# A change to a kernel

A Trainium2 kernel in Tile for eight cores. Each change is traced through the code before it is run; then its result is given, and at the end why.

## The inputs

From the reference program:

~~~python
kernel_name = 'mk_audio_tower_d1_tok_audfeat512_r4_164f15'
~~~

The reference program's inputs, by name, type and shape, before any split over the cores:

~~~text
x: bfloat16 [64, 512, 128]
L0_tok_W0: bfloat16 [128, 1024]
L0_tok_b0: bfloat16 [128]
L0_tok_pos0: bfloat16 [1, 127, 128]
L0_tok_W1: bfloat16 [128, 2048]
L0_tok_b1: bfloat16 [128]
L0_tok_pos1: bfloat16 [1, 63, 128]
L0_tok_W2: bfloat16 [128, 4096]
L0_tok_b2: bfloat16 [128]
L0_tok_pos2: bfloat16 [1, 31, 128]
L0_tok_scale_emb: bfloat16 [3, 128]
L0_attn_W_qkv: bfloat16 [128, 1536]
L0_attn_W_out: bfloat16 [512, 128]
L0_attn_b_out: bfloat16 [128]
L0_ffn_gate_w: bfloat16 [8, 128]
L0_ffn_gate_b: bfloat16 [8]
L0_ffn_sw1: bfloat16 [2, 512, 128]
L0_ffn_sb1: bfloat16 [2, 512]
L0_ffn_sw2: bfloat16 [2, 128, 512]
L0_ffn_sb2: bfloat16 [2, 128]
L0_ffn_rw1: bfloat16 [8, 512, 128]
L0_ffn_rb1: bfloat16 [8, 512]
L0_ffn_rw2: bfloat16 [8, 128, 512]
L0_ffn_rb2: bfloat16 [8, 128]
~~~

## The kernel

This version passes the check below.

~~~python
import numpy as np
import concourse.tile as tile
from concourse import mybir, bass
AX = ("core_a", "core_b", "hbm")
BF = mybir.dt.bfloat16
F32 = mybir.dt.float32
H16 = mybir.dt.float16
ALU = mybir.AluOpType
ACT = mybir.ActivationFunctionType
X = mybir.AxisListType.X
NT = 221
G = 4
GC = 2 * NT
SEG = [(0, 127, 4, 8), (127, 63, 8, 16), (190, 31, 16, 32)]
def input_shard_spec():
    return {"x": (AX, None, None)}
def kernel(tc, ins, outs):
    nc = tc.nc
    out = outs[0]
    PS = bass.MemoryType.PSUM
    from contextlib import ExitStack
    es = ExitStack()
    with es:
        cp = es.enter_context(tc.tile_pool(name="const", bufs=1))
        wk = es.enter_context(tc.tile_pool(name="work", bufs=2))
        zp = es.enter_context(tc.tile_pool(name="zp", bufs=4, space=PS))
        mp = es.enter_context(tc.tile_pool(name="mp", bufs=3, space=PS))
        rp = es.enter_context(tc.tile_pool(name="rp", bufs=1, space=PS))
        ident = nc.inline_tensor(np.eye(128, dtype=np.float32), name="ident_np")
        idb = cp.tile([128, 128], BF, name="idb")
        nc.gpsimd.dma_start(idb[:], ident[:])
        idh = cp.tile([128, 128], H16, name="idh")
        nc.vector.tensor_copy(idh[:], idb[:])
        mhalf = cp.tile([128, 4], F32, name="mhalf")
        nc.vector.memset(mhalf[:], -0.5)
        ones1 = cp.tile([1, 128], BF, name="ones1")
        nc.vector.memset(ones1[:], 1.0)
        xT = cp.tile([128, 1, 4096], BF, name="xT")
        WT = [cp.tile([128, 8 * 2 ** i, 128], BF, name=f"WT{i}") for i in range(3)]
        xf = ins["x"].rearrange("b t f -> (b t) f")
        nc.sync.dma_start_transpose(xT[:, :, 0:2048], xf[0:2048, :])
        for i in range(3):
            nc.sync.dma_start_transpose(WT[i][:], ins[f"L0_tok_W{i}"][:, :])
        xv = xT[:].rearrange("p o (b t) -> p (o b) t", t=512)
        posT = cp.tile([128, NT], F32, name="posT")
        for i, (o, n, s, T) in enumerate(SEG):
            pt = cp.tile([128, 128], BF, name=f"pt{i}")
            nc.gpsimd.dma_start(pt[:n, :], ins[f"L0_tok_pos{i}"][0, :, :])
            bs = cp.tile([128, 2], BF, name=f"bs{i}")
            nc.gpsimd.dma_start(bs[:, 0:1], ins[f"L0_tok_b{i}"][:].rearrange("(d o) -> d o", o=1))
            nc.gpsimd.dma_start(bs[:, 1:2], ins["L0_tok_scale_emb"][i, :].rearrange("(d o) -> d o", o=1))
            ps = mp.tile([128, 512], BF, name="mm")
            nc.tensor.transpose(ps[:, :n], pt[:n, :], idb[:n, :n])
            bsum = wk.tile([128, 1], F32, name="bsum")
            nc.vector.tensor_tensor(bsum[:], bs[:, 0:1], bs[:, 1:2], op=ALU.add)
            nc.vector.tensor_scalar(posT[:, o:o + n], ps[:, :n], bsum[:], None, op0=ALU.add)
        wqkv = cp.tile([128, 1536], BF, name="wqkv")
        nc.gpsimd.dma_start(wqkv[:], ins["L0_attn_W_qkv"][:, :])
        hT = cp.tile([128, 8, 256], H16, name="hT")
        nc.vector.memset(hT[:, :, NT:], 0.0)
        hTok = cp.tile([128, 8, 2, 128], H16, name="hTok")
        h2 = cp.tile([128, 8, 2, 128], F32, name="h2")
        fin = cp.tile([128, 8, 256], BF, name="fin")
        W1T = cp.tile([128, 10, 512], BF, name="W1T")
        W2T = cp.tile([128, 4, 10, 128], BF, name="W2T")
        b1T = cp.tile([128, 40], F32, name="b1T")
        gwT = cp.tile([128, 8], BF, name="gwT")
        gb = cp.tile([128, 8], BF, name="gb")
        sb2 = cp.tile([2, 128], BF, name="sb2")
        ones2 = cp.tile([2, 128], BF, name="ones2")
        rb2 = cp.tile([8, 128], BF, name="rb2")
        def load_ffn():
            nc.sync.dma_start_transpose(W1T[:, 0:2, :].rearrange("p e f -> p (e f)").unsqueeze(1), ins["L0_ffn_sw1"].rearrange("e f d -> (e f) d"))
            nc.sync.dma_start_transpose(W1T[:, 2:10, :].rearrange("p e f -> p (e f)").unsqueeze(1), ins["L0_ffn_rw1"].rearrange("e f d -> (e f) d"))
            nc.sync.dma_start_transpose(W2T[:, :, 0:2, :].rearrange("p c e d -> p c (e d)"), ins["L0_ffn_sw2"].rearrange("e d f -> (e d) f"))
            nc.sync.dma_start_transpose(W2T[:, :, 2:10, :].rearrange("p c e d -> p c (e d)"), ins["L0_ffn_rw2"].rearrange("e d f -> (e d) f"))
            b1n = cp.tile([40, 128], BF, name="b1n")
            nc.scalar.dma_start(b1n[0:8, :], ins["L0_ffn_sb1"].rearrange("e (c p) -> (e c) p", p=128))
            nc.scalar.dma_start(b1n[8:40, :], ins["L0_ffn_rb1"].rearrange("e (c p) -> (e c) p", p=128))
            ps = mp.tile([128, 512], BF, name="mm")
            nc.tensor.transpose(ps[:, :40], b1n[:], idb[:40, :40])
            nc.vector.tensor_copy(b1T[:], ps[:, :40])
            gwn = cp.tile([8, 128], BF, name="gwn")
            nc.scalar.dma_start(gwn[:], ins["L0_ffn_gate_w"][:, :])
            ps = mp.tile([128, 512], BF, name="mm")
            nc.tensor.transpose(ps[:, :8], gwn[:], idb[:8, :8])
            nc.vector.tensor_copy(gwT[:], ps[:, :8])
            nc.scalar.dma_start(gb[:], ins["L0_ffn_gate_b"].rearrange("(o d) -> o d", o=1).to_broadcast([128, 8]))
            nc.scalar.dma_start(sb2[:], ins["L0_ffn_sb2"][:, :])
            nc.vector.memset(ones2[:], 1.0)
            nc.scalar.dma_start(rb2[:], ins["L0_ffn_rb2"][:, :])
        def embed(H, step=4):
            for i, (o, n, s, T) in enumerate(SEG):
                ps = mp.tile([128, 512], F32, name="mm")
                for t in range(T):
                    nc.tensor.matmul(ps[:, :4 * n].rearrange("p (b n) -> p b n", b=4), WT[i][:, t, :],
                                     xv[:, 4 * H:4 * H + 4, t:t + s * (n - 1) + 1:s], start=t == 0, stop=t == T - 1)
                    if t % step == step - 1 and t < T - 1:
                        yield
                for g in range(2):
                    ov = hT[:, 4 * H + 2 * g:4 * H + 2 * g + 2, o:o + n]
                    iv = ps[:, 2 * g * n:2 * (g + 1) * n].rearrange("p (b n) -> p b n", b=2)
                    pv = posT[:, o:o + n].unsqueeze(1).to_broadcast([128, 2, n])
                    nc.vector.tensor_tensor(ov, iv, pv, op=ALU.add)
                yield
        def layernorm(src, dst, tag, n=4):
            st = wk.tile([128, 4, 6], F32, name="st" + tag)
            mv = wk.tile([128, 4, 2], F32, name="mv" + tag)
            for c in range(n):
                nc.vector.bn_stats(st[:, c, :], src[:, c, :])
            for c in range(n):
                nc.vector.bn_aggr(mv[:, c, :], st[:, c, :])
            rs = wk.tile([128, 4], F32, name="rs" + tag)
            nc.gpsimd.tensor_scalar(rs[:, :n], mv[:, :n, 1], 1e-5, None, op0=ALU.add)
            nc.gpsimd.tensor_tensor(rs[:, :n], rs[:, :n], mhalf[:, :n], op=ALU.pow)
            yield
            for c in range(n):
                nc.vector.tensor_scalar(dst[:, c, :], src[:, c, :], mv[:, c, 0:1], rs[:, c:c + 1], op0=ALU.subtract, op1=ALU.mult)
        def run(*gens):
            gens = [list_steps(x) for x in gens]
            pos = [0.0] * len(gens)
            live = [True] * len(gens)
            while any(live):
                k = min((i for i in range(len(gens)) if live[i]), key=lambda i: pos[i])
                try:
                    if len(gens[k]) > 2:
                        with tc.high_priority(offset=gens[k][2]):
                            next(gens[k][0])
                    else:
                        next(gens[k][0])
                    pos[k] += 1.0 / gens[k][1]
                except StopIteration:
                    live[k] = False
        def list_steps(x):
            return x
        def take(it, n):
            for _ in range(n):
                try:
                    yield next(it)
                except StopIteration:
                    return
        run((embed(0, 99), 3))
        wout = cp.tile([128, 4, 128], BF, name="wout")
        nc.gpsimd.dma_start(wout[:], ins["L0_attn_W_out"].rearrange("(c p) d -> p c d", p=128))
        bout = cp.tile([128, 128], BF, name="bout")
        nc.gpsimd.dma_start(bout[:], ins["L0_attn_b_out"].rearrange("(o d) -> o d", o=1).to_broadcast([128, 128]))
        NA = 4
        Abuf = [cp.tile([128, 8, 256], H16, name=f"A{i}") for i in range(NA)]
        for a in Abuf:
            nc.vector.memset(a[:], 0.0)
        k8 = np.arange(1, 9, dtype=np.float32)
        invk_np = nc.inline_tensor(np.tile(1.0 / k8, (128, 4)).astype(np.float32), name="invk_np")
        invk = cp.tile([128, 32], F32, name="invk")
        nc.gpsimd.dma_start(invk[:], invk_np[:])
        rst_np = nc.inline_tensor(np.tile((np.arange(8) != 0).astype(np.float32), (128, 4)), name="rst_np")
        rst = cp.tile([128, 32], F32, name="rst")
        nc.gpsimd.dma_start(rst[:], rst_np[:])
        def const(name, arr, dt):
            t = cp.tile(list(arr.shape), dt, name=name)
            src = nc.inline_tensor(np.ascontiguousarray(arr.astype(np.float32)), name=name + "_np")
            nc.gpsimd.dma_start(t[:], src[:])
            return t
        r128 = np.arange(128)
        tri = const("tri", r128[:, None] < r128[None, :], H16)
        iota16 = const("iota16", np.tile(np.arange(1, 17), (128, 1)), F32)
        hmask = const("hmask", -1.0 * (((r128[:, None] // 16) % 4) == (np.arange(256)[None, :] // 64)).reshape(128, 2, 128), F32)
        k16 = np.arange(16)
        invk16 = const("invk16", np.tile(1.0 / (k16 + 1), (128, 1)), F32)
        rst16 = const("rst16", np.tile(k16 != 0, (128, 1)), F32)
        ones128 = cp.tile([128, 128], H16, name="ones128")
        nc.vector.memset(ones128[:], 1.0)
        errA = cp.tile([128, 8, 16], F32, name="errA")
        errS = cp.tile([128, 8], F32, name="errS")
        c8b = [cp.tile([128, 2, 8, 8], F32, name=f"c8_{i}") for i in range(2)]
        ntb = [cp.tile([128, 2, 8], F32, name=f"nt_{i}") for i in range(2)]
        smb = [cp.tile([128, 2, 8], F32, name=f"sm8_{i}") for i in range(2)]
        Pzb = [cp.tile([128, 2, 4, 64], H16, name=f"Pz_{i}") for i in range(2)]
        for i in range(2):
            nc.gpsimd.memset(c8b[i][:], 0.0)
            nc.gpsimd.memset(ntb[i][:], -1.0)
            nc.gpsimd.memset(smb[i][:], 0.0)
            nc.gpsimd.memset(Pzb[i][:], 0.0)
        ebase = cp.tile([128, 32], F32, name="ebase")
        nc.gpsimd.memset(ebase[:], float(np.e))
        qkv = {}
        OTs = {}
        ATd = {}
        IM = (128, NT - 128)
        xnTs = {}
        lastT = [None]
        def tk(t, b0, nb):
            return t[:, b0:b0 + nb].rearrange("p b c d -> p (b c) d")
        def preA(g):
            hg = tk(hTok, 2 * g, 2)
            hTf = hT[:, 2 * g:2 * g + 2].rearrange("p b t -> p (b t)")
            if g == 0:
                pt = mp.tile([128, 512], H16, name="mm")
                for c in range(4):
                    nc.tensor.transpose(pt[:, c * 128:(c + 1) * 128], hTf[:, c * 128:(c + 1) * 128], idh[:])
                nc.scalar.copy(hg.rearrange("p c d -> p (c d)"), pt[:])
            else:
                nc.sync.dma_start_transpose(hg, hTf)
            yield
            xn = wk.tile([128, 4, 128], H16, name="xn")
            yield from layernorm(hg, xn[:], "1")
            nc.gpsimd.tensor_tensor(tk(h2, 2 * g, 2), hg, bout[:].unsqueeze(1).to_broadcast([128, 4, 128]), op=ALU.add)
            xnT = wk.tile([128, 512], H16, name="xnT")
            xnTs[g] = xnT
            if g == 0:
                pt = mp.tile([128, 512], H16, name="mm")
                for c in range(4):
                    nc.tensor.transpose(pt[:, c * 128:(c + 1) * 128], xn[:, c, :], idh[:])
                nc.scalar.copy(xnT[:], pt[:])
            else:
                for c in range(4):
                    lastT[0] = nc.sync.dma_start_transpose(xnT[:, c * 128:(c + 1) * 128].unsqueeze(1), xn[:, c, :])
            yield
        def preB(g):
            xnT = xnTs[g]
            qk = wk.tile([128, 8, GC], H16, name="qk")
            v = wk.tile([128, 2, 2, 512], H16, name="v")
            qkv[g] = (qk, v)
            work = [("q", c, 0) for c in (0, 4, 1, 5, 2, 6, 3, 7)] + [("v", b, jc) for b in range(2) for jc in range(2)]
            for i in range(0, 12, 2):
                for kind, c, jc in work[i:i + 2]:
                    ps = mp.tile([128, 512], F32, name="mm")
                    if kind == "q":
                        nc.tensor.matmul(ps[:, :GC].rearrange("p (b n) -> p b n", b=2), wqkv[:, c * 128:(c + 1) * 128], xnT[:].rearrange("p (b t) -> p b t", b=2)[:, :, :NT], start=True, stop=True)
                        nc.scalar.activation(qk[:, c, :], ps[:, :GC], ACT.Copy, scale=0.125 if c < 4 else 1.0)
                    else:
                        nc.tensor.matmul(ps[:IM[jc], :], xnT[:, c * 256 + jc * 128:c * 256 + jc * 128 + IM[jc]], wqkv[:, 1024:1536], start=True, stop=True)
                        nc.scalar.activation(v[:IM[jc], c, jc, :], ps[:IM[jc], :], ACT.Copy)
                yield
        def s1all():
            zs = {}
            def zmm(q):
                B, r = divmod(q, 4)
                it, quad = divmod(r, 2)
                g, b = divmod(B, 2)
                qk = qkv[g][0]
                im = IM[it]
                z = [zp.tile([128, 512], F32, name="z") for _ in range(2)]
                zs[q] = z
                for hp in range(2):
                    for par in range(2):
                        c = quad * 2 + hp
                        nc.tensor.matmul(z[par][:im, hp * NT:(hp + 1) * NT],
                                         qk[par * 64:par * 64 + 64, c, b * NT + it * 128:b * NT + it * 128 + im],
                                         qk[par * 64:par * 64 + 64, 4 + c, b * NT:(b + 1) * NT], start=True, stop=True)
            zmm(0)
            for q in range(32):
                B, r = divmod(q, 4)
                it, quad = divmod(r, 2)
                im = IM[it]
                A = Abuf[(2 * B + it) % NA]
                c8 = c8b[B % 2]
                nt = ntb[B % 2]
                sm8 = smb[B % 2]
                z = zs.pop(q)
                if q < 31:
                    zmm(q + 1)
                for par in range(2):
                    for hp in range(2):
                        nc.vector.max(c8[:im, it, quad * 4 + hp * 2 + par, :], z[par][:im, hp * NT:(hp + 1) * NT])
                    if par == 0:
                        yield
                q4 = slice(quad * 4, quad * 4 + 4)
                cs = wk.tile([128, 4, 8], F32, name="cs")
                csf = cs[:im].rearrange("p a b -> p (a b)")
                nc.vector.tensor_tensor_scan(csf, rst[:im], c8[:im, it, q4, :].rearrange("p a b -> p (a b)"), 0.0, op0=ALU.mult, op1=ALU.add)
                nc.vector.scalar_tensor_tensor(csf, csf, -1.0, invk[:im], op0=ALU.add, op1=ALU.mult)
                nc.vector.tensor_reduce(nt[:im, it, q4], cs[:im], axis=X, op=ALU.max, negate=True)
                yield
                for par in range(2):
                    for hp in range(2):
                        hh = quad * 4 + hp * 2 + par
                        nc.scalar.activation(A[:im, hh, :NT], z[par][:im, hp * NT:(hp + 1) * NT], ACT.Relu, bias=nt[:im, it, hh:hh + 1], accum_out=sm8[:im, it, hh:hh + 1])
                    if par == 0:
                        yield
                if quad == 1:
                    AT = wk.tile([128, 16, 128], H16, name="AT", bufs=4)
                    ir = 128 if it == 0 else 96
                    nc.sync.dma_start_transpose(AT[:, :, :ir], A[:ir].rearrange("p h j -> p (h j)"))
                    ATd.setdefault(B, []).append(AT)
                yield
        def s2(B):
            g, b = divmod(B, 2)
            qk, v = qkv[g]
            A2 = [Abuf[(2 * B + it) % NA] for it in range(2)]
            c8 = c8b[B % 2]
            nt = ntb[B % 2]
            Pz = Pzb[B % 2]
            fl = wk.tile([128, 2, 8], H16, name="fl")
            nc.vector.tensor_scalar(fl[:], smb[B % 2][:], 1.0001, None, op0=ALU.is_gt)
            pr_ = rp.tile([128, 512], F32, name="mm")
            nc.tensor.matmul(pr_[:, 0:8], tri[:], fl[:, 0, :], start=True, stop=True)
            nc.tensor.matmul(pr_[:, 8:16], tri[:], fl[:, 1, :], start=True, stop=False)
            nc.tensor.matmul(pr_[:, 8:16], ones128[:], fl[:, 0, :], start=False, stop=True)
            yield
            sid = errA[:, B]
            nc.vector.scalar_tensor_tensor(sid, pr_[:, 0:16], 1.0, fl[:].rearrange("p a b -> p (a b)"), op0=ALU.add, op1=ALU.mult)
            diag = Pz[:].rearrange("p i b x -> p (i b) x")
            dg = bass.AP(diag.tensor, diag.offset, [diag.ap[0], [64, 8], [48, 2], [1, 16]])
            Pc = wk.tile([128, 16, 16], H16, name="Pc")
            nc.vector.tensor_tensor(Pc[:], iota16[:].unsqueeze(1).to_broadcast([128, 16, 16]), sid.unsqueeze(2).to_broadcast([128, 16, 16]), op=ALU.is_equal)
            nc.gpsimd.tensor_copy(dg, Pc[:].rearrange("p (a b) x -> p a b x", b=2))
            yield
            pT = rp.tile([128, 512], H16, name="mm")
            for it in range(2):
                nc.tensor.transpose(pT[:, it * 128:(it + 1) * 128], Pc[:, it * 8:(it + 1) * 8, :].rearrange("p h x -> p (h x)"), idh[:])
            yield
            PT = wk.tile([128, 256], H16, name="PT")
            nc.scalar.copy(PT[:], pT[:, :256])
            R = rp.tile([128, 512], F32, name="mm")
            for it in range(2):
                for par in range(2):
                    for blk in range(4):
                        nc.tensor.matmul(R[blk * 32:blk * 32 + 32, :NT], Pz[:IM[it], it, blk, par * 32:par * 32 + 32], A2[it][:IM[it], blk * 2 + par, :NT],
                                         start=(it == 0 and par == 0), stop=(it == 1 and par == 1), skip_group_check=True, tile_position=(0, blk * 32))
            yield
            c16 = wk.tile([128, 16], F32, name="c16")
            z2 = wk.tile([128, NT], F32, name="z2")
            nc.vector.max(c16[:, 0:8], R[:, :NT])
            nc.vector.match_replace(z2[:], c16[:, 0:8], R[:, :NT], -1e30)
            nc.vector.max(c16[:, 8:16], z2[:])
            yield
            cs2 = wk.tile([128, 16], F32, name="cs2")
            nc.vector.tensor_tensor_scan(cs2[:], rst16[:], c16[:], 0.0, op0=ALU.mult, op1=ALU.add)
            nc.vector.scalar_tensor_tensor(cs2[:], cs2[:], -1.0, invk16[:], op0=ALU.add, op1=ALU.mult)
            delta = wk.tile([128, 1], F32, name="delta")
            nc.vector.tensor_reduce(delta[:], cs2[:], axis=X, op=ALU.max)
            nc.vector.tensor_scalar(delta[:], delta[:], 0.0, None, op0=ALU.max)
            nc.gpsimd.tensor_tensor(errS[:, B:B + 1], c16[:, 15:16], delta[:], op=ALU.subtract)
            Rm = wk.tile([128, 256], H16, name="Rm")
            nc.vector.tensor_scalar(Rm[:, :NT], R[:, :NT], delta[:], None, op0=ALU.min)
            yield
            pR = rp.tile([128, 512], H16, name="mm")
            for jc in range(2):
                nc.tensor.transpose(pR[:IM[jc], jc * 128:(jc + 1) * 128], Rm[:, jc * 128:jc * 128 + IM[jc]], idh[:])
            yield
            RT = wk.tile([128, 256], H16, name="RT")
            nc.scalar.copy(RT[:, :128], pR[:, :128])
            nc.scalar.copy(RT[:IM[1], 128:], pR[:IM[1], 128:256])
            yield
            pO = rp.tile([128, 512], F32, name="mm")
            for jc in range(2):
                for blk in range(4):
                    nc.tensor.matmul(pO[blk * 32:blk * 32 + 32, :128], RT[:IM[jc], jc * 128 + blk * 32:jc * 128 + blk * 32 + 32], v[:IM[jc], b, jc, blk * 128:(blk + 1) * 128],
                                     start=jc == 0, stop=jc == 1, skip_group_check=True, tile_position=(0, blk * 32))
            yield
            Oc = wk.tile([128, 2, 128], H16, name="Oc")
            nc.vector.tensor_tensor(Oc[:], pO[:, :128].unsqueeze(1).to_broadcast([128, 2, 128]), hmask[:], op=ALU.mult)
            yield
            ATs = ATd[B]
            OT = wk.tile([128, 4, NT], H16, name="OT")
            for p2 in range(2):
                ps = mp.tile([128, 512], F32, name="mm")
                for pp in range(2):
                    pr = p2 * 2 + pp
                    nc.tensor.matmul(ps[:, pp * NT:(pp + 1) * NT], Oc[p2 * 64:p2 * 64 + 64, pp, :], PT[p2 * 64:p2 * 64 + 64, :NT], start=True, stop=False, skip_group_check=True, tile_position=(p2 * 64, 0))
                    for it in range(2):
                        im = IM[it]
                        for jc in range(2):
                            jn = IM[jc]
                            for par in range(2):
                                h = pr * 2 + par
                                nc.tensor.matmul(ps[par * 64:par * 64 + 64, pp * NT + it * 128:pp * NT + it * 128 + im],
                                                 v[:jn, b, jc, h * 64:(h + 1) * 64], ATs[it][:jn, h * 2 + jc, :im],
                                                 start=False, stop=jc == 1, skip_group_check=True)
                yield
                nc.vector.tensor_copy(OT[:, p2 * 2:p2 * 2 + 2, :], ps[:, :2 * NT].rearrange("p (a n) -> p a n", a=2))
            ps = mp.tile([128, 512], F32, name="mm")
            outproj(ps, OT)
            yield
            for c in range(2):
                nc.vector.tensor_tensor(h2[:IM[c], B, c], ps[:IM[c], c * 128:(c + 1) * 128], h2[:IM[c], B, c], op=ALU.add)
        def outproj(ps, OT):
            for c in range(2):
                for k in range(4):
                    nc.tensor.matmul(ps[:IM[c], c * 128:(c + 1) * 128], OT[:, k, c * 128:c * 128 + IM[c]], wout[:, k, :], start=k == 0, stop=k == 3)
        heads = {}
        def head(key, src, nb):
            nC = 2 * nb
            xn = wk.tile([128, 4, 128], H16, name="xn2")
            yield from layernorm(src, xn[:], "2", nC)
            yield
            pt = mp.tile([128, 512], H16, name="mm")
            for c in range(nC):
                nc.tensor.transpose(pt[:, c * 128:(c + 1) * 128], xn[:, c, :], idh[:])
            yield
            xT2 = wk.tile([128, 512], H16, name="xT2")
            nc.vector.tensor_copy(xT2[:, :nC * 128], pt[:, :nC * 128])
            yield
            pg = mp.tile([128, 512], F32, name="mm")
            for c in range(nC):
                nc.tensor.matmul(pg[:, c * 8:(c + 1) * 8], xT2[:, c * 128:(c + 1) * 128], gwT[:], start=True, stop=True)
            yield
            lg = wk.tile([128, nC, 8], F32, name="lg" + str(nb))
            nc.vector.tensor_tensor(lg[:], pg[:, :nC * 8].rearrange("p (c e) -> p c e", e=8), gb[:].unsqueeze(1).to_broadcast([128, nC, 8]), op=ALU.add)
            m8 = wk.tile([128, nC, 8], F32, name="m8" + str(nb))
            for c in range(nC):
                nc.vector.max(m8[:, c, :], lg[:, c, :])
            ex = wk.tile([128, nC, 8], F32, name="ex" + str(nb))
            nc.vector.tensor_tensor(ex[:], lg[:], m8[:, :, 0:1].to_broadcast([128, nC, 8]), op=ALU.subtract)
            nc.scalar.activation(ex[:], ex[:], ACT.Tanh, scale=0.5)
            yield
            den = wk.tile([128, nC, 8], F32, name="den" + str(nb))
            nc.vector.tensor_scalar(den[:], ex[:], -1.0, 1.0, op0=ALU.mult, op1=ALU.add)
            nc.vector.reciprocal(den[:], den[:])
            nc.vector.scalar_tensor_tensor(ex[:], ex[:], 1.0, den[:], op0=ALU.add, op1=ALU.mult)
            sm = wk.tile([128, nC], F32, name="sm" + str(nb))
            nc.vector.tensor_reduce(sm[:], ex[:], axis=X, op=ALU.add)
            nc.vector.reciprocal(sm[:], sm[:])
            mk = wk.tile([128, nC, 8], F32, name="mk" + str(nb))
            nc.vector.tensor_tensor(mk[:], lg[:], m8[:, :, 1:2].to_broadcast([128, nC, 8]), op=ALU.is_ge)
            nc.vector.tensor_tensor(ex[:], ex[:], mk[:], op=ALU.mult)
            cwt = wk.tile([128, nC, 8], F32, name="cwt" + str(nb))
            nc.vector.tensor_tensor(cwt[:], ex[:], sm[:].unsqueeze(2).to_broadcast([128, nC, 8]), op=ALU.mult)
            cwb = wk.tile([128, nC, 8], BF, name="cwb" + str(nb))
            nc.vector.tensor_copy(cwb[:], cwt[:])
            yield
            pcw = mp.tile([128, 512], BF, name="mm")
            for c in range(nC):
                nc.tensor.transpose(pcw[:8, c * 128:(c + 1) * 128], cwb[:, c, :], idb[:])
            yield
            cwT = wk.tile([8, 512], BF, name="cwT")
            nc.vector.tensor_copy(cwT[:, :nC * 128], pcw[:8, :nC * 128])
            heads[key] = (xT2, cwt, cwT)
            yield
        def body(key, h2g, fing, nb, wide):
            xT2, cwt, cwT = heads[key]
            nC = 2 * nb
            xv2 = xT2[:, :nb * 256].rearrange("p (b t) -> p b t", b=nb)[:, :, :NT]
            acc = wk.tile([128, 4, 128], F32, name="acc")
            hrs = {}
            pend = []
            def w1(e, half):
                if half == 0:
                    hrs[e] = wk.tile([128, 4, GC], H16, name="hr", bufs=3)
                hr = hrs[e]
                for c in (2 * half, 2 * half + 1):
                    ps = (zp if wide[0] else mp).tile([128, 512], F32, name="z" if wide[0] else "mm")
                    nc.tensor.matmul(ps[:, :nb * NT].rearrange("p (b n) -> p b n", b=nb), W1T[:, e, c * 128:(c + 1) * 128], xv2, start=True, stop=True)
                    nc.scalar.activation(hr[:, c, :nb * NT], ps[:, :nb * NT], ACT.Gelu, bias=b1T[:, e * 4 + c:e * 4 + c + 1])
            def w2(ps, es_, cs):
                for c in cs:
                    cm = IM[c % 2]
                    o = ps[:cm, c * 128:(c + 1) * 128]
                    first = True
                    if es_[0] == 0:
                        nc.tensor.matmul(o, ones2[:, :cm], sb2[:], start=True, stop=False)
                        nc.tensor.matmul(o, cwT[:, c * 128:c * 128 + cm], rb2[:], start=False, stop=False)
                        first = False
                    for ee in es_:
                        for k in range(4):
                            nc.tensor.matmul(o, hrs[ee][:, k, c // 2 * NT + c % 2 * 128:c // 2 * NT + c % 2 * 128 + cm], W2T[:, k, ee, :], start=first, stop=(ee == es_[-1] and k == 3))
                            first = False
            def comb(ps, e):
                if e == 1:
                    pv = ps[:].rearrange("p (b c d) -> p b c d", c=2, d=128)
                    av = acc[:].rearrange("p (b c) d -> p b c d", c=2)
                    hv = h2g.rearrange("p (b c) d -> p b c d", c=2)
                    for c in range(2):
                        nc.vector.tensor_tensor(av[:IM[c], :nb, c], pv[:IM[c], :nb, c], hv[:IM[c], :, c], op=ALU.add)
                else:
                    for c in range(nC):
                        cm = IM[c % 2]
                        dst = acc[:cm, c, :] if e < 9 else fing[:cm, c // 2, c % 2 * 128:c % 2 * 128 + 128]
                        nc.vector.scalar_tensor_tensor(dst, ps[:cm, c * 128:(c + 1) * 128], cwt[:cm, c, e - 2:e - 1], acc[:cm, c, :], op0=ALU.mult, op1=ALU.add)
            ps = None
            for e in range(11):
                if ps is not None:
                    comb(ps, e - 2)
                    ps = None
                if e < 10:
                    w1(e, 0)
                    yield
                    w1(e, 1)
                if e >= 2:
                    ps = mp.tile([128, 512], F32, name="mm")
                    w2(ps, [0, 1] if e == 2 else [e - 1], range(nC))
                yield
            comb(ps, 9)
        nc.gpsimd.memset(fin[:, :, 128:], 0.0)
        run((preA(0), 3))
        run((preB(0), 7))
        nc.sync.dma_start_transpose(xT[:, :, 2048:], xf[2048:, :])
        E1 = embed(1)
        def drain(gen):
            for _ in gen:
                pass
        def slow():
            invf = wk.tile([128, 224], F32, name="invf", bufs=1)
            inv_np = nc.inline_tensor(np.tile(1.0 / np.arange(1, 225), (128, 1)).astype(np.float32), name="invf_np")
            nc.sync.dma_start(invf[:], inv_np[:])
            with tc.For_i(0, G, 1) as gi:
                hg = hTok[:, bass.ds(gi * 2, 2)].rearrange("p b c d -> p (b c) d")
                h2g = h2[:, bass.ds(gi * 2, 2)].rearrange("p b c d -> p (b c) d")
                fing = fin[:, bass.ds(gi * 2, 2)]
                xn = wk.tile([128, 4, 128], H16, name="xn")
                drain(layernorm(hg, xn[:], "1"))
                nc.gpsimd.tensor_tensor(h2g, hg, bout[:].unsqueeze(1).to_broadcast([128, 4, 128]), op=ALU.add)
                xnT = wk.tile([128, 512], H16, name="xnT")
                pt = mp.tile([128, 512], H16, name="mm")
                for c in range(4):
                    nc.tensor.transpose(pt[:, c * 128:(c + 1) * 128], xn[:, c, :], idh[:])
                nc.scalar.copy(xnT[:], pt[:])
                xnTs["s"] = xnT
                drain(preB("s"))
                qk, v = qkv["s"]
                for b in range(2):
                    OT = wk.tile([128, 4, NT], H16, name="OT")
                    ATs = []
                    for it in range(2):
                        im = IM[it]
                        zc = wk.tile([128, 8, 256], F32, name="zc", tag="every")
                        cf = wk.tile([128, 8, 256], F32, name="cf", tag="every")
                        def zquad(quad):
                            z = [zp.tile([128, 512], F32, name="z") for _ in range(2)]
                            for hp in range(2):
                                for par in range(2):
                                    c = quad * 2 + hp
                                    nc.tensor.matmul(z[par][:im, hp * NT:(hp + 1) * NT],
                                                     qk[par * 64:par * 64 + 64, c, b * NT + it * 128:b * NT + it * 128 + im],
                                                     qk[par * 64:par * 64 + 64, 4 + c, b * NT:(b + 1) * NT], start=True, stop=True)
                            return z
                        for quad in range(2):
                            z = zquad(quad)
                            for hp in range(2):
                                for par in range(2):
                                    nc.scalar.copy(zc[:im, quad * 4 + hp * 2 + par, :NT], z[par][:im, hp * NT:(hp + 1) * NT])
                        with tc.For_i(0, 28, 1) as r:
                            for h in range(8):
                                m = wk.tile([128, 8], F32, name="m8s")
                                nc.vector.max(m[:im], zc[:im, h, :NT])
                                nc.vector.match_replace(zc[:im, h, :NT], m[:im], zc[:im, h, :NT], -1e30)
                                nc.vector.tensor_copy(cf[:im, h, bass.ds(r * 8, 8)], m[:im])
                        ntf = wk.tile([128, 8], F32, name="ntf")
                        for h in range(8):
                            nc.vector.tensor_tensor_scan(cf[:im, h, :224], ones128[:im, 0:1].to_broadcast([im, 224]), cf[:im, h, :224], 0.0, op0=ALU.mult, op1=ALU.add)
                            nc.vector.scalar_tensor_tensor(cf[:im, h, :224], cf[:im, h, :224], -1.0, invf[:im], op0=ALU.add, op1=ALU.mult)
                        nc.vector.tensor_reduce(ntf[:im], cf[:im, :, :224], axis=X, op=ALU.max, negate=True)
                        A = Abuf[it]
                        for quad in range(2):
                            z = zquad(quad)
                            for h in range(4):
                                hh = quad * 4 + h
                                nc.scalar.activation(A[:im, hh, :NT], z[h % 2][:im, h // 2 * NT:(h // 2 + 1) * NT], ACT.Relu, bias=ntf[:im, hh:hh + 1])
                        AT = wk.tile([128, 16, 128], H16, name="AT", bufs=4)
                        ATs.append(AT)
                        for q in range(4):
                            pt = mp.tile([128, 512], H16, name="mm")
                            for j in range(4):
                                hj = q * 4 + j
                                nc.tensor.transpose(pt[:, j * 128:j * 128 + im], A[:im, hj // 2, hj % 2 * 128:hj % 2 * 128 + 128], idh[:im, :im])
                            nc.vector.tensor_copy(AT[:, q * 4:q * 4 + 4, :im], pt[:].rearrange("p (a i) -> p a i", a=4)[:, :, :im])
                    for p2 in range(2):
                        ps = mp.tile([128, 512], F32, name="mm")
                        for pp in range(2):
                            pr = p2 * 2 + pp
                            for it in range(2):
                                im = IM[it]
                                for jc in range(2):
                                    jn = IM[jc]
                                    for par in range(2):
                                        h = pr * 2 + par
                                        nc.tensor.matmul(ps[par * 64:par * 64 + 64, pp * NT + it * 128:pp * NT + it * 128 + im],
                                                         v[:jn, b, jc, h * 64:(h + 1) * 64], ATs[it][:jn, h * 2 + jc, :im],
                                                         start=jc == 0, stop=jc == 1, skip_group_check=True)
                        nc.vector.tensor_copy(OT[:, p2 * 2:p2 * 2 + 2, :], ps[:, :2 * NT].rearrange("p (a n) -> p a n", a=2))
                    ps = mp.tile([128, 512], F32, name="mm")
                    outproj(ps, OT)
                    for c in range(2):
                        nc.vector.tensor_tensor(h2g[:IM[c], 2 * b + c], ps[:IM[c], c * 128:(c + 1) * 128], h2g[:IM[c], 2 * b + c], op=ALU.add)
                drain(head("s", h2g, 2))
                drain(body("s", h2g, fing, 2, [True]))
        if True:
            S1 = s1all()
            W = [False]
            U = [(0, 2), (2, 2), (4, 2), (6, 1), (7, 1)]
            F = {}
            def hd(u):
                b0, nb = U[u]
                yield from head(u, tk(h2, b0, nb), nb)
                F[u] = body(u, tk(h2, b0, nb), fin[:, b0:b0 + nb], nb, W)
            def chain(*gens):
                for x in gens:
                    yield from x() if callable(x) else x
            for k in range(9):
                jobs = []
                if k == 8:
                    W[0] = True
                if k < 8:
                    jobs.append((take(S1, 16), 16))
                if k >= 1:
                    jobs.append((s2(k - 1), 15))
                if k == 0:
                    def late():
                        for _ in range(4):
                            yield
                        yield from preA(1)
                    jobs.append((late(), 7))
                if k <= 1:
                    jobs.append((take(E1, 7 + 99 * k), 7))
                if k % 2 == 0 and 2 <= k <= 4:
                    jobs.append((preA((k + 2) // 2), 3))
                if k % 2 == 1 and k < 7:
                    jobs.append((preB((k + 1) // 2), 9))
                if k in (3, 5, 7):
                    f = (k - 3) // 2
                    jobs.append((chain(hd(f), lambda f=f: take(F[f], 8 if k == 7 else 5)), 17 if k == 7 else 14))
                if k in (4, 6):
                    jobs.append((take(F[(k - 4) // 2], 11), 11))
                if k in (5, 7):
                    jobs.append((F[(k - 5) // 2], 7))
                if k == 8:
                    jobs.append((F[2], 14))
                    jobs.append((chain(hd(3), lambda: take(F[3], 3)), 14))
                run(*jobs)
                if k == 0:
                    with tc.issue_after(lastT[0].ins):
                        load_ffn()
            run((hd(4), 9), (F[3], 18))
            run((F[4], 21))
        eb = wk.tile([128, 2], F32, name="eb")
        nc.vector.tensor_reduce(eb[:, 0:1], errA[:].rearrange("p a b -> p (a b)"), axis=X, op=ALU.max)
        nc.vector.tensor_scalar(eb[:, 0:1], eb[:, 0:1], 16.5, None, op0=ALU.is_gt)
        nc.vector.tensor_reduce(eb[:, 1:2], errS[:], axis=X, op=ALU.max)
        ebh = wk.tile([128, 1], H16, name="ebh")
        nc.vector.scalar_tensor_tensor(ebh[:], eb[:, 1:2], 0.0, eb[:, 0:1], op0=ALU.is_gt, op1=ALU.max)
        pe_ = mp.tile([128, 512], F32, name="mm")
        nc.tensor.matmul(pe_[:, 0:1], ones128[:], ebh[:], start=True, stop=True)
        nc.vector.tensor_copy(fin[96:128, 7, 128:129], pe_[96:128, 0:1])
        ov = out.rearrange("(r b) t d -> r (b t) d", r=8)
        def publish(u):
            b0, nb = U[u]
            every = wk.tile([128, 8, nb * 256], BF, name=f"every{nb}", tag="every")
            with tc.collective(replica_groups=[list(range(8))], shared_outs=[every[:]], sems=1) as cc:
                inc = cc.remote_dma_broadcast_einops(every[:], fin[:, b0:b0 + nb].rearrange("p b f -> p (b f)"), remote_sem=cc.sems[0], repeat="R p f -> S p R f")
                cc.wait_inc(cc.sems[0], inc, acquire=[every[:]])
            for c in range(2 * nb):
                cm = IM[c % 2]
                r0 = (b0 + c // 2) * NT + c % 2 * 128
                nc.sync.dma_start(ov[:, r0:r0 + cm, :].rearrange("r p d -> p r d"), every[:cm, :, c * 128:(c + 1) * 128])
            return every
        for u in range(len(U)):
            every = publish(u)
        fmax = wk.tile([128, 1], F32, name="fmax")
        nc.vector.tensor_reduce(fmax[96:128], every[96:128, :, 128], axis=X, op=ALU.max)
        ei = wk.tile([128, 1], mybir.dt.int32, name="ei")
        nc.vector.tensor_copy(ei[96:128], fmax[96:128])
        flag = nc.values_load(ei[96:97, 0:1], min_val=0, max_val=128)
        with tc.If(flag > 0):
            slow()
            for u in range(len(U)):
                publish(u)
~~~

## The check

Each version is built for the chip and then run in the instruction-level simulator with its race detector on. The run must end, and the outputs must be finite and agree with the reference within bounds. A version can fail by a data race, a semaphore race, a deadlock, NaN or inf, wrong values, a read of memory that it has not written, or a refusal by the build. The simulator fills memory that was never written with NaN and refuses most reads of bytes that still belong to an earlier tile. Tile gives a tile its slot at its first write; tiles of one tag take their slots in the order in which the code first writes them, while other ready work may be reordered; a deadlock over slots is found when the kernel is built.

## Change 1, to the kernel above

~~~diff
--- before.py
+++ after.py
@@ -436,7 +436,7 @@
             pend = []
             def w1(e, half):
                 if half == 0:
-                    hrs[e] = wk.tile([128, 4, GC], H16, name="hr", bufs=3)
+                    hrs[e] = wk.tile([128, 4, GC], H16, name="hr", bufs=5)
                 hr = hrs[e]
                 for c in (2 * half, 2 * half + 1):
                     ps = (zp if wide[0] else mp).tile([128, 512], F32, name="z" if wide[0] else "mm")
@@ -478,7 +478,15 @@
                     w1(e, 1)
                 if e >= 2:
                     ps = mp.tile([128, 512], F32, name="mm")
-                    w2(ps, [0, 1] if e == 2 else [e - 1], range(nC))
+                    if e == 2:
+                        for c in range(nC):
+                            yield
+                            w2(ps, [0, 1], [c])
+                    else:
+                        yield
+                        w2(ps, [e - 1], range(nC // 2))
+                        yield
+                        w2(ps, [e - 1], range(nC // 2, nC))
                 yield
             comb(ps, 9)
         nc.gpsimd.memset(fin[:, :, 128:], 0.0)
@@ -608,19 +616,19 @@
                     jobs.append((preB((k + 1) // 2), 9))
                 if k in (3, 5, 7):
                     f = (k - 3) // 2
-                    jobs.append((chain(hd(f), lambda f=f: take(F[f], 8 if k == 7 else 5)), 17 if k == 7 else 14))
+                    jobs.append((chain(hd(f), lambda f=f: take(F[f], 16 if k == 7 else 8)), 25 if k == 7 else 17))
                 if k in (4, 6):
-                    jobs.append((take(F[(k - 4) // 2], 11), 11))
+                    jobs.append((take(F[(k - 4) // 2], 21), 21))
                 if k in (5, 7):
-                    jobs.append((F[(k - 5) // 2], 7))
+                    jobs.append((F[(k - 5) // 2], 14))
                 if k == 8:
-                    jobs.append((F[2], 14))
-                    jobs.append((chain(hd(3), lambda: take(F[3], 3)), 14))
+                    jobs.append((F[2], 26))
+                    jobs.append((chain(hd(3), lambda: take(F[3], 5)), 16))
                 run(*jobs)
                 if k == 0:
                     with tc.issue_after(lastT[0].ins):
                         load_ffn()
-            run((hd(4), 9), (F[3], 18))
+            run((hd(4), 9), (F[3], 35))
             run((F[4], 21))
         eb = wk.tile([128, 2], F32, name="eb")
         nc.vector.tensor_reduce(eb[:, 0:1], errA[:].rearrange("p a b -> p (a b)"), axis=X, op=ALU.max)
~~~

### Trace

1. Hunks in order.
 - `name="hr", bufs=3` becomes `bufs=5`: SBUF pool `work`, tag `hr`.
 - In `body`, the single `w2(...)` call is split. At `e == 2` there is one call per `c` with a `yield` before each; otherwise there are two calls over halves of `range(nC)`, each after a `yield`. This touches one `mm` PSUM tile per `e` and the generator interleaving.
 - `take` counts and pacing weights change for k = 3 to 8.
 - The tail weight of `F[3]` goes from 18 to 35.

2. SBUF space. One `hr` slot is 4*442*2 = 3536 B, padded to 3552, so growth is 7104 B.
 - The `const` pool adds up as follows: xT 8192, WT 14336, W1T and W2T 20480, Abuf 16384, h2 8192, hT/hTok/fin 12288, wqkv 3072, and about 11300 for the rest. That is about 94300 B.
 - The `work` pool at two slots each: qk 7072, v 4096, `every` 8192, acc 2048, OT 1792, five tiles of 1024 (xn, xnT, xn2, xT2, cwT) and about 5600 small, so about 68000 B doubled. AT adds 16384, invf 896 and hr 17760.
 - The total is near 197300 B against about 208 KiB. The gap is over 15 KB, so space closes. PSUM stays at 4+3+1 = 8 banks.

3. Does every body still run to its end? Yields of `body` with nb=2:
 - e=0 and e=1 give 2 each. e=2 gives 1+4+1 = 6. e=3..9 give 1+2+1 = 4 each, 28 in all. e=10 gives 2+1 = 3. The total is 41. With nb=1, e=2 gives 4 and the total is 39.
 - F[0] takes 8 at k=3, 21 at k=4 (29 so far), and the rest (12, then `comb(ps, 9)`) at k=5, where the generator itself is given to `run` and is exhausted.
 - F[1] does the same over k=5,6,7. F[2] takes 16 at k=7 and is exhausted at k=8. F[3] takes 5 at k=8 and is exhausted in the tail, and F[4] is run alone. Weights such as 16 or 21 only set pace, because `while any(live)` drains everything. Every `fin` block is written before `publish`.

4. Does the split change the sum? At e=2 the old call looped `for c in cs` over 0..3 with `es_=[0,1]`; four calls with `[c]` give the same matmuls. For e=3..10, `range(2)` then `range(2,4)` cover nC=4, and `range(1)` then `range(1,2)` cover nC=2. `first = True` is set inside the loop over `c`, so each column block still opens with `start`. The arithmetic is unchanged.

5. PSUM bits. A start in column block c=1 clears the written bits of the whole bank on its quadrants (the Trainium skill, PSUM page). Is any group open then? Block c=0 has all its k steps issued, ending in `stop`, before the `yield`. Matmuls start and complete in program order on TensorE, and cleared bits leave c=0's data intact. Matmuls of other generators between the yields write other tiles, and two live PSUM tiles never share a bank. Whether the scheduler could hoist the `ones2` start of c=1 ahead of c=0's accumulation is the same question within the unsplit call; the two instructions write one bank of one tile and keep queue order. The yields only add foreign instructions between them.

6. Is `ps` read too early? `comb(ps, e - 2)` stands at the head of the next trip, after both halves in code. It reads all of `ps`, so the dependency covers both halves. `ps` is a local of each generator, so no other generator rebinds it. At the end of k=3, F[0] stands after yield 8 with c=0,1 written; c=2,3 follow at k=4 into the same still-live tile.

7. Lifetime of `hr`. Block e is written in `w1(e, ·)` and last read by `w2` at e+1. One body therefore holds at most three (0,1,2 at e=2) and two afterwards. Overlaps:
 - k=5: F[1] starts at position 9/17 = 0.53, where F[0] is near yield 36 (e=9, blocks 8 and 9). F[1] writes block 2 at about 13/17 = 0.76, where F[0] is near yield 40 and holds at most block 9. That makes four.
 - k=7: F[2] starts at 9/25 and writes block 2 at 0.52, where F[1] is near yield 36–37 with blocks 8 and 9. That makes five, and the pool has five. F[1] writes no more `hr`, since e=10 skips `w1`.
 - k=8: F[3] writes block 2 at 13/16 = 0.81, where F[2] is near yield 38 with block 9. That makes four.
 No `hr` write waits on a read that lies behind it in code.

8. Slots of `mm` in `mp` (3). Could holders block each other? A body holds its w2 `ps` from the first w2 matmul to `comb`, and `w1` of the next trip comes after that `comb`, so a body that allocates no longer holds that `ps`. `s2` holds one across a yield and copies it before it writes the next, and `head` does likewise.
 - k=7: users are s2, the chain and F[1]. At most two are held across a yield when the third allocates. At most two are held when the third allocates.
 - k=8 and the tail: `w1` uses `zp` (S1 is finished), and there are no more than three `mp` users.
 - k=3: preB, s2 and the chain. preB holds nothing across a yield.

9. k=5 has four users: F[0], s2, the chain in `head`, and preB. Three may be held when preB wants a fourth. The new fact is that F[0]'s `ps` may be half written, so its release needs more TensorE matmuls and not only `comb`. Do those matmuls depend on preB's tile? They read `hrs[e-1]`, written one trip earlier, and `W2T`; neither comes from preB. They are not first writes either, so the tag's order does not hold them back. Being ready, they can be scheduled past preB's waiting matmul. There is no data cycle and the tag's order does not hold those matmuls back, so the wait is likely finite.

10. Other tags across bodies. `acc`, `xT2` and `cwT` have two slots. hd(2) at k=7 reuses u=0's, which ended at k=5; hd(3) reuses u=1's, ended at k=7; hd(4) reuses u=2's, ended at k=8. The two-slot `cwt2` follows u0,u1,u2 and `cwt1` holds u3,u4. The first write of `acc` is at e=3; for F[2] that is after F[0] has ended.

11. `slow()` drains `body` in one go, so the new yields do nothing there. No new engine, operand form, semaphore or DMA is added.

12. Weighing. The riskiest new access is the half-filled `mm` tile held across yields at k=5, with preB as a fourth user. It is closed because the rest of `w2` reads only `hrs[ee]` and `W2T`, both already written in code. The rest of the risk is a slot-order cycle not visible by hand. The forecast is that the version passes.

Verdict before the run: it passes the check (chance of passing: 88 in 100).

### Result

The version passed the check.

## Why change 1 passed

A near version deadlocked:

~~~text
concourse.bass_interp.DeadlockException: Deadlock detected!
Tile hr_2784 (needed by I-2787, InstActivation from kernel.py::444) is waiting for a slot of tag 'hr' (without tag= or offset=, a tile's tag is its name) of pool 'work' (bufs=3); all of that tag's slots are held by hr_2616, hr_2747, hr_2755.
Tile mm_2797 (needed by I-2798, InstMatmult from kernel.py::443) is waiting for a slot of tag 'mm' (without tag= or offset=, a tile's tag is its name) of pool 'mp' (bufs=3); all of that tag's slots are held by mm_2785, mm_2788, mm_2794.
[cut]
~~~

From that version to this one:

~~~diff
--- before.py
+++ after.py
@@ -437,5 +437,5 @@
             def w1(e, half):
                 if half == 0:
-                    hrs[e] = wk.tile([128, 4, GC], H16, name="hr", bufs=3)
+                    hrs[e] = wk.tile([128, 4, GC], H16, name="hr", bufs=5)
                 hr = hrs[e]
                 for c in (2 * half, 2 * half + 1):
~~~

The tightest place is k == 7, where F[1] finishes beside the chain that runs hd(2) and then F[2].

F[1] has 12 steps left at weight 14. F[2]'s body steps come after nine head steps at weight 25. F[1] writes block 9 at 5/14 = 0.357 and F[2] writes block 0 at 9/25 = 0.36. Block 8 is still unread, because its `w2` starts at 7/14 = 0.50. F[2] wants block 1 at 11/25 = 0.44 and block 2 at 13/25 = 0.52, while the second half of block 8's `w2` comes at 0.57. The live blocks are then 8, 9, 0, 1 and 2, and `name="hr", bufs=5` holds exactly five.

With `bufs=3`, the likely reading is that hr_2616 is block 8, hr_2747 and hr_2755 are blocks 9 and 0, and hr_2784 is block 1. Its activations cannot run, so the `w1` tiles keep all three `mm` slots and mm_2797 waits. Block 8's `w2` needs a new `mm` tile whose first write comes later in code, so nothing is freed. The rules are in the check's text: slots are given at first write, in code order within a tag. The pairing with blocks is inferred from the spacing of the names.

On a chip. No chip run of this version is shown, and a pass in the simulator leaves that open.

The trace in hindsight. The forecast was right. One phrase is false: step 7 says that each block is last read by `w2` at e+1, but block 0 is read at e == 2, with `[0, 1]`. Its count of three at e=2 already allows for that, so nothing else changes. Step 7 decided it: its k=7 line counts five live `hr` blocks, and the recount agrees (block 2 at 13/25 = 0.52, F[1] at yield 37, block 8 half read). It does not say how a shortage would close into a deadlock through `mm`; the near run shows that. Step 9's doubt, a fourth `mp` user beside a half-filled tile at k=5, rested on how the scheduler treats ready matmuls; the pass settles it for the build. The space sum in step 2 used rounded small tiles, and the successful build settles that too. Step 5 on PSUM bits rests on the PSUM page and the unchanged matmul order.

To carry over. When a generator that keeps tiles across yields is split or repaced, recount the live tiles of each tag at the step where two instances overlap. Check also whether the read that frees a slot first needs a tile of another tag whose holders wait for that slot.
